# A change to a kernel

A Trainium2 kernel in raw Bass. Each change is traced through the code before it is run; then its result is given, and at the end why.

## The inputs

From the reference program:

~~~python
kernel_name = 'mk_sandwich_d2_jaxref_r8_24cd88'
~~~

The reference program's inputs, by name, type and shape:

~~~text
L0_attn_x: float32 [4, 512, 256]
L0_attn_w_qkv: float32 [6144, 256]
L0_attn_w_o: float32 [256, 2048]
L0_ffn_ln_w: float32 [256]
L0_ffn_ff_ln_w: float32 [256]
L0_ffn_wq: float32 [256, 2048]
L0_ffn_wk: float32 [256, 512]
L0_ffn_wv: float32 [256, 512]
L0_ffn_wo: float32 [2048, 256]
L0_ffn_wg: float32 [256, 16]
L0_ffn_w1: float32 [16, 256, 256]
L0_ffn_w3: float32 [16, 256, 256]
L0_ffn_w2: float32 [16, 256, 256]
L1_attn_ln_q_g: float32 [256]
L1_attn_ln_q_b: float32 [256]
L1_attn_Wq: float32 [256, 256]
L1_attn_bq: float32 [256]
L1_attn_ln_kv_g: float32 [256]
L1_attn_ln_kv_b: float32 [256]
L1_attn_Wkv: float32 [256, 512]
L1_attn_bkv: float32 [512]
L1_attn_ln_h_g: float32 [16]
L1_attn_ln_h_b: float32 [16]
L1_attn_Wo: float32 [256, 256]
L1_attn_bo: float32 [256]
L1_ffn_gate_w: float32 [16, 256]
L1_ffn_w_gate_up: float32 [16, 256, 352]
L1_ffn_w_down: float32 [16, 176, 256]
L1_ffn_shared_gate_up: float32 [256, 704]
L1_ffn_shared_down: float32 [352, 256]
~~~

## The kernel

This version passes the check below. Parts that the changes do not touch are left out, as marked.

~~~python
import numpy as np
from contextlib import ExitStack
import concourse.bass as bass
from concourse import mybir
F32 = mybir.dt.float32
F32R = mybir.dt.float32r
ALU = mybir.AluOpType
ACT = mybir.ActivationFunctionType
AX = mybir.AxisListType
ds = bass.ds
IOA = bass.IndirectOffsetOnAxis
I32 = mybir.dt.int32
U32 = mybir.dt.uint32
P = 128
BATCH, SEQ, DIM = 4, 512, 256
TOKENS = BATCH * SEQ
TILES = TOKENS // P
TB = SEQ // P
KD = DIM // P
EPS = 1e-5
A_HEADS, A_HD, WINDOW = 16, 128, 64
A_SPAN = P + WINDOW
A_SCALE = float(1.0 / np.sqrt(A_HD))
NEG = -1e30
EXPERTS, SHARED, TOP_K = 16, 2, 4
M0_HIDDEN, M1_HIDDEN = 256, 176
class Chain:
    def __init__(self, eng, sem):
        self.eng, self.sem, self.n, self.base = eng, sem, 0, 0
# ... lines 30 to 33 left out
    def wait(self, mark=None):
        self.eng.wait_ge(self.sem, self.n + self.base if mark is None else mark)
class Core:
# ... lines 37 to 39 left out
    def sb(self, name, shape, dt=F32):
        return self.ctx.enter_context(self.nc.sbuf_tensor(name, shape, dt))
    def sem(self, name):
        self.sems.append(self.nc.alloc_semaphore(name=name))
        return self.sems[-1]
    def free_semaphores(self):
# ... lines 46 to 52 stand in the diff
        def sb(name, shape, dt=F32):
            return st.enter_context(nc.sbuf_tensor(name, shape, dt))
# ... lines 55 to 65 stand in the diff
        pt = sb("a_pt", [P, TB, A_SPAN])
        ot = sb("a_ot", [P, 2, TOKENS])
        p_q, p_k, p_v = pb("p_q", [P, SEQ]), pb("p_k", [P, SEQ]), pb("p_v", [P, SEQ])
        p_s = pb("p_s", [P, 2, SEQ])
        p_t, p_t2 = pb("p_t", [P, SEQ]), pb("p_t2", [P, SEQ])
# ... lines 71 to 78 stand in the diff
        s_v = sem("a_s_v")
        s_sc = sem("a_s_sc")
        s_mx = sem("a_s_mx")
        s_exp = sem("a_s_exp")
# ... lines 83 to 91 left out
        s_d = sem("a_s_d")
        def on(eng, sem_, value):
            if not isinstance(value, int) or value > 0:
                eng.wait_ge(sem_, value)
# ... lines 96 to 121 stand in the diff
                if isinstance(i, int):
                    return 0 <= i * U + u - back < PAIRS * U
# ... lines 124 to 149 stand in the diff
                    on(pe, s_mx, n)
                    if out_of(u) is not None and alive(i, u, 3):
                        pe.wait_ge(s_ya, outs_before(i, u) + 1)
                    for t in range(TB):
                        lo = WINDOW if t == 0 else 0
                        mm = pe.matmul(scores[:, t // 2, t % 2, lo:A_SPAN], q_r[:, u % 2, t * P:(t + 1) * P],
                                       k_r[:, u % 2, t * P - WINDOW + lo:(t + 1) * P], start=True, stop=True)
                    mm.then_inc(s_sc, 1)
                def turn(i, u):
                    n, slot = i * U + u - 2, u % 2
                    pe.wait_ge(s_pn, n + 1)
                    on(pe, s_pto, n)
                    for t in range(TB):
                        pe.transpose(p_t[:, t * P:(t + 1) * P], s_m[:, slot, t, WINDOW:A_SPAN], c.ident[:, :])
                    for t in range(1, TB):
                        mm = pe.transpose(p_t2[0:WINDOW, t * P:(t + 1) * P], s_m[:, slot, t, 0:WINDOW], c.ident[:, :])
# ... lines 166 to 177 stand in the diff
                    n, b = i * U + u - 3, out_of(u)
                    done = outs_before(i, u)
                    on(pe, s_ya, done)
                    pe.wait_ge(s_wo, (i + (0 if u >= 3 else -1)) * 16 + 16)
                    pe.wait_ge(s_ot, n + 1)
                    pe.wait_ge(s_mx, n + 3 if alive(i, u, 0) else PAIRS * U)
                    for t in range(TB):
                        for slot in range(2):
                            tok = b * SEQ + t * P
                            mm = pe.matmul(yps[:, t // 2, t % 2, :], ot[:, slot, tok:tok + P], wo[:, slot, :],
                                           start=(slot == 0), stop=(slot == 1))
                    mm.then_inc(s_y, 1)
                def step(i, u):
                    if alive(i, u, 0):
                        qk(i, u, 0, p_q)
                        qk(i, u, 1, p_k)
                    if out_of(u) is not None and alive(i, u, 3):
# ... lines 195 to 201 stand in the diff
                    if alive(i, u, 0):
                        scores_of(i, u)
                passes(pe, step)
            @block.scalar
            def _(act):
                def turned(i, u):
                    n = i * U + u - 2
                    act.wait_ge(s_tr, n + 1)
                    on(act, s_ov, n)
                    act.activation(pt[:, :, 0:P], p_t[:, :].rearrange("p (t n) -> p t n", t=TB), ACT.Copy)
                    act.activation(pt[WINDOW:P, 0:TB - 1, P:A_SPAN],
                                   p_t2[0:WINDOW, P:].rearrange("p (t n) -> p t n", t=TB - 1)[:, :, 0:WINDOW],
# ... lines 214 to 222 stand in the diff
                    slot, b = v // BATCH, v % BATCH
                    act.wait_ge(s_ov, n + 1)
                    if slot == 0:
                        on(act, s_y, i * BATCH - BATCH + b + 1)
                    act.activation(ot[:, slot, b * SEQ:(b + 1) * SEQ], p_o[:, :], ACT.Copy).then_inc(s_ot, 1)
                def exp(i, u):
                    n = i * U + u
# ... lines 230 to 232 left out
                        x = act.activation(s_m[:, u % 2, t, lo:], s_m[:, u % 2, t, lo:], ACT.Exp, bias=nmx[:, u % 2, t:t + 1],
                                           scale=A_SCALE, accum_out=den[:, u % 2, t:t + 1])
                    x.then_inc(s_exp, 1)
# ... lines 236 to 253 stand in the diff
                    dve.tensor_tensor(prod[0:H, 2 * j + 1, :], bank[H:P, :], c.sinA[H:P, :], ALU.mult)
                    dve.tensor_tensor(prod[H:P, 2 * j + 1, :], bank[0:H, :], c.sinA[0:H, :], ALU.mult).then_inc(s_prod, 1)
                def mask(i, u):
                    n = i * U + u
                    dve.wait_ge(s_sc, n + 1)
                    on(dve, s_tr, n - 1)
# ... lines 260 to 267 left out
                def inverse(i, u):
                    n, slot = i * U + u - 1, (u - 1) % 2
                    dve.wait_ge(s_exp, n + 1)
                    on(dve, s_pn, n - 1)
                    dve.reciprocal(rden[:, slot, :], den[:, slot, :]).then_inc(s_rd, 1)
# ... lines 273 to 279 left out
                def step(i, u):
                    if alive(i, u, 0):
                        rope(i, u, 0, p_q)
                    if alive(i, u, 1):
                        inverse(i, u)
                    if alive(i, u, 0):
                        rope(i, u, 1, p_k)
                    if out_of(u) is not None and alive(i, u, 3):
                        add_y(i, u)
                    if alive(i, u, 0):
                        mask(i, u)
                dve.memset(c.Y[:, :, :], 0.0)
                dve.memset(s_m[:, :, 0, 0:WINDOW], 0.0)
                dve.memset(pt[0:WINDOW, :, P:A_SPAN], 0.0).then_inc(s_z, 1)
# ... lines 294 to 296 left out
            def _(pool):
                def rope(i, u, j, dst):
                    n = i * U + u
                    pool.wait_ge(s_prod, 2 * n + 1 + j)
                    on(pool, s_sc, n - 1)
                    pool.tensor_tensor(dst[:, u % 2, :], prod[:, 2 * j, :], prod[:, 2 * j + 1, :], ALU.add).then_inc(s_rope, 1)
                def normalise(i, u):
                    n, slot = i * U + u - 1, (u - 1) % 2
                    pool.wait_ge(s_rd, n + 1)
                    pool.tensor_tensor(s_m[:, slot, :, :], s_m[:, slot, :, :],
                                       rden[:, slot, :].rearrange("p (t o) -> p t o", o=1).to_broadcast([P, TB, A_SPAN]),
                                       ALU.mult).then_inc(s_pn, 1)
                def step(i, u):
                    if alive(i, u, 0):
                        rope(i, u, 0, q_r)
                    if alive(i, u, 1):
# ... lines 313 to 318 stand in the diff
def skewed(steps):
    for at in range(min(steps), GROUPS + max(steps)):
        for level in sorted(steps):
            if 0 <= at - level < GROUPS:
                steps[level](at - level)
def norm_stage(nc, c, name, x_dram=None, add=None, residual=True, post=None, outs=(), out_dram=None,
               fetch=None, store=None, keep=None, acc=None, gate=None,
               rows_in=None, base=False):
    with ExitStack() as st:
        def sb(n, shape, dt=F32):
            return st.enter_context(nc.sbuf_tensor(f"{name}_{n}", shape, dt))
        def sem(n):
            return c.sem(f"{name}_{n}")
# ... lines 332 to 335 left out
        sdy, sdx, sdn = sb("sdy", [P, TILES]), sb("sdx", [P, TILES]), sb("sdn", [P, TILES])
        rsy, rsx, rsn = sb("rsy", [P, TILES]), sb("rsx", [P, TILES]), sb("rsn", [P, TILES])
        p_t = [st.enter_context(nc.psum_tensor(f"{name}_pt{i}", [P, SEQ], F32)) for i in range(4)]
# ... lines 339 to 345 stand in the diff
        s_sum = [sem(f"sum_loaded{g}") for g in range(GROUPS)] if acc else None
        part = [c.Y if not base else sb("part0", [P, TILES, DIM]), sb("part1", [P, TILES, DIM])] if acc else None
        s_base, = sems(base, "base_added")
# ... lines 349 to 354 left out
        s_hi, = sems(split, "high_part")
# ... lines 356 to 362 left out
        with nc.Block() as block:
            @block.sync
            def _(sp):
                if x_dram is not None:
                    for g in range(GROUPS):
                        sp.dma_start(c.X[:, g * TB:(g + 1) * TB, :],
                                     x_dram[g].rearrange("(t p) d -> p t d", p=P)).then_inc(s_ld, 16)
                        sp.wait_ge(s_ld, 16 * (g + 1))
                if acc:
                    for g in range(GROUPS):
                        for dst, src in zip(part, acc):
                            sp.dma_start(dst[:, g * TB:(g + 1) * TB, :], rows_of(src, g)).then_inc(s_sum[g], 16)
# ... lines 375 to 389 left out
            def _(dve):
# ... lines 391 to 410 left out
                def scaled(src, mv, rs, ready, dst, done):
                    def do(g):
                        dve.wait_ge(ready, g + 1)
                        for t in tiles(g):
                            x = dve.tensor_scalar(dst(t), src[:, t, :], mv[:, t, 0:1], rs[:, t:t + 1],
                                                  ALU.subtract, ALU.mult)
                        x.then_inc(done, 1)
                    return do
# ... lines 419 to 425 stand in the diff
                                x = dve.scalar_tensor_tensor(lo[:, k, g * SEQ:(g + 1) * SEQ], p_t[2 * (g % 2) + k][:, :],
                                                             1.0 if scale is None else scale[:, k:k + 1],
                                                             hi[:, k, g * SEQ:(g + 1) * SEQ].bitcast(F32),
                                                             ALU.mult, ALU.subtract)
                            continue
                        for k in range(KD):
                            to, src = dst[:, k, g * SEQ:(g + 1) * SEQ], p_t[2 * (g % 2) + k][:, :]
# ... lines 433 to 439 left out
                steps = {}
# ... lines 441 to 445 left out
                if has_y:
                    if base:
                        steps[-1] = add_base
                    steps[0] = stats(c.Y, sty, s_sty, y_ready)
                    steps[1] = mean(sty, s_sty, mvy, s_mvy)
                    steps[3] = inverse(sdy, s_sdy, rsy, s_rsy)
                    steps[4] = scaled(c.Y, mvy, rsy, s_rsy, lambda t: c.Y[:, t, :], s_yn)
# ... lines 453 to 484 left out
            def _(act):
# ... lines 486 to 504 left out
                def rms_rows(g):
                    act.wait_ge(s_rsn, g + 1)
                    for t in tiles(g):
                        x = act.activation(src_rows(t), c.XN[:, t, :], ACT.Copy, scale=rsn[:, t:t + 1])
                    x.then_inc(s_rows, 1)
                def norm(g):
                    act.wait_ge(s_scr, TB * (g + 1))
                    a, b = g * TB, (g + 1) * TB
# ... lines 513 to 519 stand in the diff
                                                   ACT.Copy, scale=1.0 if scale is None else scale[:, k:k + 1])
                            x.then_inc(s_hi, 1)
                def store_rows(g):
                    act.wait_ge(s_rows if post else s_xn, g + 1)
                    src = rows[:, g, :, :] if post else c.XN[:, g * TB:(g + 1) * TB, :]
                    act.dma_start(rows_of(store, g), src).then_inc(c.s_stored, 16)
                steps = {}
                if store is not None:
                    steps[17] = store_rows
                if has_y:
                    steps[2] = root(mvy, s_mvy, sdy, s_sdy)
                if has_xn:
                    steps[8] = root(mvx, s_mvx, sdx, s_sdx)
                if post == "rms":
                    steps[11], steps[12], steps[15] = squares, rms, rms_rows
                if post == "ln":
                    steps[11], steps[12] = squares, norm
                    steps[13] = root(mvn, s_mvn, sdn, s_sdn)
                skewed(steps)
            def logits(pe, g):
# ... lines 540 to 542 left out
                for t in tiles(g):
                    for k in range(KD):
                        x = pe.matmul(c.p_lg[:, t * EXPERTS:(t + 1) * EXPERTS], c.HT[:, k, t * P:(t + 1) * P], c.gw[:, k, :],
# ... lines 546 to 563 left out
B_HEADS, B_KV, B_HD = 32, 8, 64
B_PAIRS = B_KV // 2
B_REP = B_HEADS // B_KV
B_UNITS = B_PAIRS * B_REP
def attention1(nc, c, w_dram, wo_dram, cos_dram, sin_dram):
    ITEMS = 2 * TB
# ... lines 570 to 573 left out
    VLAG = CLAG + 1
    TOTAL = B_UNITS * ITEMS
    LOADS = {}
# ... lines 577 to 587 left out
    with ExitStack() as st:
        def sb(name, shape, dt=F32):
            return st.enter_context(nc.sbuf_tensor("b_" + name, shape, dt))
        def pb(name):
            return st.enter_context(nc.psum_tensor("b_" + name, [P, SEQ], F32))
        def sem(name):
            return c.sem("b_" + name)
# ... lines 595 to 599 left out
        v_s = sb("v", [P, TB, B_PAIRS * P])
# ... lines 601 to 606 left out
        pt = sb("pt", [P, 2, 2, TB, SEQ])
        ot_halves = (c.Y[:, :, :].rearrange("p (m a) d -> p m (a d)", a=2), sb("ot", [P, B_UNITS // 2, SEQ]))
        p_proj, p_s, p_t = [pb("pj0"), pb("pj1")], [pb("s0"), pb("s1")], [pb("t0"), pb("t1")]
        p_o, p_y = pb("o"), pb("y")
        p_s.append(p_y)
        s_w, s_z, s_h = sem("weights"), sem("zeros"), sem("h_copied")
        s_proj, s_prod, s_rope, s_kp = sem("projected"), sem("read"), sem("rotated"), sem("k_padded")
# ... lines 614 to 622 left out
        with nc.Block() as block:
            @block.sync
            def _(sp):
                sp.dma_start(w[:, :, :, :, :], w_dram).then_inc(s_w, 16)
                sp.dma_start(cos[:, :], cos_dram).then_inc(s_w, 16)
                sp.dma_start(sin[:, :], sin_dram).then_inc(s_w, 16)
                sp.dma_start(wo[:, :, :], wo_dram).then_inc(s_w, 16)
                sp.wait_ge(s_w, 64)
            @block.tensor
            def _(pe):
                def project(b, kind, m, part=None):
                    at = LOADS[kind, m]
                    bank = p_proj[at % 2]
                    if part != 1:
                        pe.wait_ge(s_prod, b * NPROJ + (at - 1 if at > 0 else 0))
# ... lines 638 to 644 left out
                    if part != 0:
                        x.then_inc(s_proj, 1)
# ... lines 647 to 678 left out
                pe.wait_ge(s_w, 64)
                pe.wait_ge(s_z, 1)
                with pe.Fori(0, BATCH) as b:
# ... lines 682 to 686 left out
                    for g in range(TOTAL + VLAG + TB):
# ... lines 688 to 697 left out
                        at = g - ITEMS - VLAG
# ... lines 699 to 708 left out
            def _(act):
# ... lines 710 to 716 left out
                def copy_out(b, m):
                    act.wait_ge(s_ov, b * B_UNITS + m + 1)
                    act.activation(ot(m, slice(0, SEQ)), p_o[:, :], ACT.Copy).then_inc(s_ot, 1)
                with act.Fori(0, BATCH) as b:
                    act.wait_ge(s_y, b * TB)
                    x = act.activation(h[:, :, :], c.HT[:, :, ds(b * SEQ, SEQ)], ACT.Copy).then_inc(s_h, 1)
                    pad(b, 0)
                    for g in range(TOTAL + CLAG):
                        if g >= CLAG and item(g - CLAG)[1] == 0:
# ... lines 726 to 729 left out
                            act.activation(pt[:, m % 2, 0, 0:t + 1, t * P:(t + 1) * P],
                                           p_t[(g - CLAG) % 2][:, 0:keys(t)].rearrange("p (k n) -> p k n", n=P),
                                           ACT.Copy).then_inc(s_pa, 1)
# ... lines 733 to 744 left out
            def _(dve):
                def read(b, kind, m, part=None):
                    at = LOADS[kind, m]
                    bank = p_proj[at % 2]
                    if part != 1:
                        dve.wait_ge(s_proj, b * NPROJ + at + 1)
                    if kind == "v":
                        dve.tensor_copy(v_s[:, m, :], bank[:, :]).then_inc(s_prod, 1)
# ... lines 753 to 755 left out
                    if part != 1:
                        dve.wait_ge(s_rope, b * NROPE + at - TB)
# ... lines 758 to 764 left out
                dve.wait_ge(s_w, 64)
# ... lines 766 to 803 left out
            def _(pool):
                def add(b, kind, m):
                    at = LOADS[kind, m] - TB
# ... lines 807 to 830 left out
TOP_K = 4
# ... lines 832 to 848 left out
def moe(nc, c, name, hidden, const_dram, rows_dram, acc_dram, fetch, s_wm, gain, grouped, shared_dram=None):
    HC = 2 * hidden
    WC = KD * HC + 2 * DIM
    HALF = hidden // 2
    with ExitStack() as st:
        def sb(n, shape, dt=F32):
            return st.enter_context(nc.sbuf_tensor(f"{name}_{n}", shape, dt))
        def sem(n):
            return c.sem(f"{name}_{n}")
# ... lines 858 to 882 left out
        CHUNK = LISTS // CHUNKS
# ... lines 884 to 912 left out
        bank = [c.p_lg] + [st.enter_context(nc.psum_tensor(f"{name}_p{i}", [P, SEQ], F32)) for i in range(1, 8)]
# ... lines 914 to 934 left out
        with nc.Block() as block:
            @block.sync
            def _(sp):
# ... lines 938 to 943 left out
                sp.dma_start(rows_dram[0:TOKENS, DIM:RCOLS].rearrange("(t p) e -> p t e", p=P), wt[:, :, :]).then_inc(s_gain, 16)
                sp.wait_ge(s_gain, 16)
            @block.tensor
            def _(pe):
# ... lines 948 to 955 left out
                def lists(i):
                    pe.wait_ge(s_la, i + 1)
                    pe.wait_ge(s_lb, i + 1)
                    for n in range(i * CHUNK, (i + 1) * CHUNK):
                        at = n % (2 * CHUNK)
# ... lines 961 to 971 left out
                def gate_up(j):
# ... lines 973 to 982 left out
                    at = None if own else weights_at(b)
                    for k in range(KD):
                        if own:
                            lhs, rhs = c.HT[:, k, b // 2 * P:(b // 2 + 1) * P], ws[:, b % 2, k * HC:(k + 1) * HC]
                        else:
                            lhs, rhs = x_t[:, b % 2, k, :], wm[:, ds(at + k * HC, HC)]
# ... lines 989 to 1028 left out
                at = {0: gate_up(0)}
# ... lines 1030 to 1044 left out
            def _(act):
# ... lines 1046 to 1048 left out
                def part_b(i, q):
                    at = (i % 2) * CHUNK + q * TOP_K
# ... lines 1051 to 1086 left out
                def copy_a(j):
# ... lines 1088 to 1090 left out
                    act.activation(a_t[0:HALF, j % 2, :, :].rearrange("p m n -> p (m n)"), p_a[j % 2][0:HALF, 0:2 * P],
                                   ACT.Copy).then_inc(s_at_own, 1)
                def copy_y(j):
# ... lines 1094 to 1101 left out
                    act.activation(out, p_y[group[j] % 2][:, 0:DIM], ACT.Copy).then_inc(s_ye, 1)
# ... lines 1103 to 1105 left out
                def routing(step):
                    if step == (3 if shared else 0):
                        act.wait_ge(s_dl, 1)
                        act.activation(ex[:, :, :], ex[:, :, :], ACT.Exp).then_inc(s_ex, 1)
                        act.activation(less[:, :], cst[:, M_TOK:M_TOK + TILES], ACT.Copy, scale=-1.0).then_inc(s_less, 1)
# ... lines 1111 to 1127 left out
                act.activation(ones[:, :], cst[:, M_SEG + 1:M_SEG + 2].to_broadcast([P, P]), ACT.Copy).then_inc(s_one, 1)
                act.activation(tri[:, :], cst[:, M_TRI:M_TRI + P], ACT.Copy).then_inc(s_one, 1)
# ... lines 1130 to 1149 left out
            def _(pool):
# ... lines 1151 to 1161 left out
                pool.tensor_tensor(ex[:, :, :], lg[:, :, :], top8[:, :, 0:1].to_broadcast(full), ALU.subtract).then_inc(s_dl, 1)
# ... lines 1163 to 1174 left out
                for i in range(SPACED):
                    pool.tensor_tensor(l_d[i], block_numbers(), block_of(CHUNKS - SPACED + i), ALU.subtract).then_inc(s_ld, 1)
# ... lines 1177 to 1193 left out
            def _(dve):
# ... lines 1195 to 1247 left out
                def positions():
# ... lines 1249 to 1252 left out
                    more = cmp[:, 0:EXPERTS * 15].rearrange("p (e j) -> p e j", e=EXPERTS)
# ... lines 1254 to 1363 left out
C_HEADS, C_HD = 16, 16
C_SLOT = 64
C_PAIRS = C_HEADS // 2
def attention2(nc, c, wq_dram, wkv_dram, wo_dram, bias_dram, bo_dram, gain_dram, cos_dram, sin_dram):
# ... lines 1368 to 1372 left out
    NP = N1 // 2
    GROUP = 8
    TURN = 3
# ... lines 1376 to 1378 left out
    QUADS = 3
    with ExitStack() as st:
        def sb(name, shape, dt=F32):
            return st.enter_context(nc.sbuf_tensor("c_" + name, shape, dt))
        def sem(name):
            return c.sem("c_" + name)
        first = st.enter_context(nc.psum_tensor("c_first", [P, 4, SEQ], F32))
        bank = [first[:, i, :] for i in range(4)]
        bank += [st.enter_context(nc.psum_tensor(f"c_bank{i}", [P, SEQ], F32)) for i in range(4, 8)]
# ... lines 1388 to 1402 left out
        v_s = sb("v", [P, TB, C_HEADS, 2 * C_HD])
        nm = sb("nm", [P, TB, C_HEADS])
        pt = sb("pt", [P, QUADS, 4, SEQ])
# ... lines 1406 to 1408 left out
        s_w, s_z, s_g, s_h = sem("weights"), sem("zeros"), sem("gains"), sem("h_copied")
        s_p, s_z0, s_scaled = sem("times_gain"), sem("first_zeros"), sem("scaled")
        s_tab, s_proj, s_qk, s_ab, s_r, s_sum = (sem(n) for n in ("tables", "proj", "qk", "products", "rotated", "sum"))
# ... lines 1412 to 1427 left out
        with nc.Block() as block:
            @block.sync
            def _(sp):
                for dst, src in ((wq[:, :, :], wq_dram), (wkv[:, :, :], wkv_dram), (wo[:, :, :], wo_dram),
# ... lines 1432 to 1435 left out
                    sp.dma_start(dst, src).then_inc(s_w, 16)
                sp.wait_ge(s_w, 128)
            @block.tensor
            def _(pe):
                def prep(b):
                    def proj(t):
# ... lines 1442 to 1449 left out
                        x.then_inc(s_proj, 1)
# ... lines 1451 to 1465 left out
                def passes(b):
# ... lines 1467 to 1469 left out
                    for step in range(STEPS):
                        if step >= GROUP and step % GROUP == TURN and step <= NP + TURN:
                            grp = step // GROUP - 1
                            slot = (step - max(step - NP, 0) + grp) % 2
# ... lines 1474 to 1480 left out
                        if f < NP:
                            grp, t, j = f // GROUP, f % GROUP // 2, f // GROUP * 2 + f % 2
                            slot = (f + turned_before(f)) % 2
# ... lines 1484 to 1542 left out
                pe.wait_ge(s_w, 128)
# ... lines 1544 to 1549 left out
            def _(act):
# ... lines 1551 to 1578 left out
                def passes(b):
                    for step in range(STEPS):
                        if step % GROUP == 0 and step and step <= NP:
                            grp = step // GROUP - 1
                            act.wait_ge(s_nm, b * NP + step)
                            act.activation(stack_q[:, :, 4 * grp:4 * grp + 4, 48:49].bitcast(F32R),
                                           nm[:, :, 4 * grp:4 * grp + 4].rearrange("p t (h o) -> p t h o", o=1),
                                           ACT.Copy).then_inc(s_nh, 1)
                        if step % GROUP == TURN and GROUP <= step <= NP + TURN:
                            grp = step // GROUP - 1
                            slot = (step - max(step - NP, 0) + grp) % 2
                            act.wait_ge(s_tr2, b * 4 + grp + 1)
                            act.activation(qt[:, 2 * grp:2 * grp + 2, :], first[:, 2 * slot:2 * slot + 2, :],
                                           ACT.Copy).then_inc(s_q2, 1)
                        g = step - SECOND
                        if 0 <= g < NP:
                            for n in (2 * g, 2 * g + 1):
# ... lines 1596 to 1598 left out
                                act.activation(pt[:, n // 4 % QUADS, n % 4, :], bank[4 + n % 3][:, :], ACT.Exp).then_inc(s_ex, 1)
                def finish(b):
                    def copied(t):
# ... lines 1602 to 1605 left out
                        act.activation(a_f[:, t % 2, :, :].rearrange("p k n -> p (k n)"), bank[4 + t % 2][:, 0:DIM],
                                       ACT.Copy).then_inc(s_af, 1)
                    tiles_of([(3, copied)])
                act.wait_ge(s_w, 128)
# ... lines 1610 to 1619 left out
            def _(dve):
                def prep(b):
# ... lines 1622 to 1627 left out
                    def products(t):
                        n = b * TB + t
                        dve.wait_ge(s_proj, n + 1)
# ... lines 1631 to 1673 left out
                def passes(b):
                    for step in range(STEPS):
                        f, grp = step, step // GROUP - 1
                        if f < NP:
                            t, j = f % GROUP // 2, f // GROUP * 2 + f % 2
                            slot = (f + max(0, (f - TURN) // GROUP)) % 2
# ... lines 1680 to 1682 left out
                        if step % GROUP == 1 and 0 <= grp < 4:
                            heads_ = slice(4 * grp, 4 * grp + 4)
                            dve.wait_ge(s_nh, b * 4 + grp + 1)
                            dve.tensor_tensor(stack_q[:, :, heads_, 49:50].bitcast(F32R),
                                              nm[:, :, heads_].rearrange("p t (h o) -> p t h o", o=1),
                                              stack_q[:, :, heads_, 48:49], ALU.subtract).then_inc(s_nl, 1)
                        m = step - SECOND - LAG
                        if m >= 0 and m % GROUP == GROUP - 1:
# ... lines 1691 to 1693 left out
                            dve.tensor_copy(o_s[:, grp, :], bank[7][:, :]).then_inc(s_oe, 1)
# ... lines 1695 to 1717 left out
                dve.memset(v_s[:, :, :, C_HD:], 1.0).then_inc(s_z0, 1)
# ... lines 1719 to 1721 left out
                dve.wait_ge(s_w, 128)
# ... lines 1723 to 1727 left out
            def _(pool):
# ... lines 1729 to 1732 left out
                def prep(b):
# ... lines 1734 to 1736 left out
                    def normed(t):
                        n = b * TB + t
                        x = qk[:, t, :].rearrange("p (i h n) -> p i h n", i=2, n=C_HD)
                        for step, (op, sig) in enumerate(((ALU.mult, s_p), (ALU.add, s_n))):
# ... lines 1741 to 1743 left out
                    def low(t):
                        n = b * TB + t
                        pool.wait_ge(s_hi, n + 1)
                        for i, (stack, at, place) in enumerate(((stack_q, t, 2), (stack_k, t % 2, 1))):
                            src = qk[:, t, i * DIM:(i + 1) * DIM].rearrange("p (h n) -> p h n", n=C_HD)
                            x = pool.tensor_tensor(stack[:, at, :, place * C_HD:(place + 1) * C_HD].bitcast(F32R), src,
                                                   stack[:, at, :, 0:C_HD], ALU.subtract)
# ... lines 1751 to 1754 left out
                copy_h(0)
                with pool.Fori(0, BATCH - 1) as b:
                    prep(b)
                    pool.wait_ge(s_proj, b * TB + TB)
# ... lines 1759 to 1765 stand in the diff
        c = Core(nc, st)
        rows0 = nc.dram_tensor("rows0", (ROWS, RCOLS), F32).ap()
        acc0 = [nc.dram_tensor(f"acc0_{i}", (ROWS, DIM), F32).ap() for i in range(2)]
        acc1 = [nc.dram_tensor(f"acc1_{i}", (ROWS, DIM), F32).ap() for i in range(2)]
# ... lines 1770 to 1775 left out
        def load(name, pairs, eps=False, apart=()):
            loaded = c.sem(name)
            with nc.Block() as block:
                @block.sync
                def _(sp):
                    for dst, src in pairs:
                        sp.dma_start(dst, src).then_inc(loaded, 16)
                    sp.wait_ge(loaded, 16 * len(pairs))
                    for dst, src in apart:
                        sp.dma_start(dst, src).then_inc(c.s_zero, 16)
# ... lines 1786 to 1788 left out
                        dve.memset(c.eps[:, :], EPS)
        with ExitStack() as raw:
            c.HT = raw.enter_context(nc.sbuf_tensor("HT", [P, KD, TOKENS], F32))
# ... lines 1792 to 1804 stand in the diff
                c.maskB = scope.enter_context(nc.sbuf_tensor("maskB", [P, SEQ], F32))
                c.rowsB = scope.enter_context(nc.sbuf_tensor("rowsB", [P, 2], F32))
                load("constants_b", ((c.maskB[:, :], b_mask), (c.rowsB[:, :], b_rows)))
                attention1(nc, c, b_w, b_wo, b_cos, b_sin)
                c.free_semaphores()
        with ExitStack() as split:
            c.HT = split.enter_context(nc.sbuf_tensor("HT0", [P, KD, TOKENS], F32))
            wc = KD * 2 * M0_HIDDEN + 2 * DIM
            c.WM = split.enter_context(nc.sbuf_tensor("WM0", [P, EXPERTS * wc], F32))
# ... lines 1814 to 1816 left out
            c.gw = split.enter_context(nc.sbuf_tensor("gate0", [P, KD, EXPERTS], F32))
            c.p_lg = split.enter_context(nc.psum_tensor("logits0", [P, SEQ], F32))
            c.s_lg, c.s_gw = c.sem("m0_logits"), c.sem("m0_gate_w")
            def fetch(sp, g):
                n = EXPERTS // GROUPS
                sp.dma_start(c.WM[:, g * n * wc:(g + 1) * n * wc].rearrange("p (e n) -> p e n", e=n),
                             m0_w[g * n:(g + 1) * n].rearrange("e p n -> p e n")).then_inc(s_wm[g], 16)
            norm_stage(nc, c, "n2", residual=False, post="rms", outs=((c.HT, ff_ln_w, None),), fetch=fetch, store=rows0,
                       keep=acc0[0], gate=m0_gate, rows_in=c.Y[:, :, :].rearrange("p (g t) d -> p g t d", g=GROUPS))
            moe(nc, c, "m0", M0_HIDDEN, m_const, rows0, acc0, fetch, s_wm, ff_ln_w, False)
            c.free_semaphores()
        with ExitStack() as two:
            c.HTq, c.HTkv = (two.enter_context(nc.sbuf_tensor(n, [P, KD, TOKENS], F32)) for n in ("HTq", "HTkv"))
            norm_stage(nc, c, "n3", add="acc", acc=acc0, post="ln", outs=((c.HTq, q_g, q_b), (c.HTkv, kv_g, kv_b)))
            attention2(nc, c, c_wq, c_wkv, c_wo, c_bias, c_bo, c_gain, c_cos, c_sin)
            c.free_semaphores()
        with ExitStack() as split:
            c.HT = split.enter_context(nc.sbuf_tensor("HT1", [P, KD, TOKENS], F32))
# ... lines 1835 to 1840 left out
            c.p_lg = split.enter_context(nc.psum_tensor("logits1", [P, SEQ], F32))
# ... lines 1842 to 1856 left out
def tables():
# ... lines 1858 to 1865 left out
    half = B_HD // 2
    inv = (f(1.0) / f(150000.0) ** (np.arange(half, dtype=f) / f(half))).astype(f)
    ang = (pos[:, None] * inv[None, :]).T
    b_cos = np.concatenate([np.cos(ang)] * 4, 0)
    b_sin = np.concatenate([np.sin(ang), np.sin(ang), -np.sin(ang), -np.sin(ang)], 0)
    key = np.arange(P)[None, :]
    b_mask = np.concatenate([np.zeros((P, SEQ - P), f), np.where(key <= query, 0, -NEG).astype(f)], 1)
    of_a = (np.arange(P) // half % 2 == 0).astype(f)
    b_rows = np.stack([of_a, 1 - of_a], 1)
    steps = np.linspace(0.0, 1.0, C_HD // 2, dtype=f)
    freq = ((f(8000.0 / 200.0) ** steps).astype(f) * f(200.0) / f(1000.0)).astype(f)
    freq = (f(200.0) * freq / f(1000.0)).astype(f)
    ang = (pos[:, None] * freq[None, :]).reshape(TB, P, -1).transpose(1, 0, 2)
# ... lines 1879 to 1884 left out
    m_const[:, M_DUMP] = TOKENS + 1 + np.arange(P)
    expert = np.arange(EXPERTS)
    before = (expert[None, :] < expert[:, None]).astype(f)[None]
    return {"ident": np.eye(P, dtype=f), "a_cos": a_cos, "a_sin": a_sin, "a_mask": a_mask, "b_cos": b_cos, "b_sin": b_sin,
            "b_mask": b_mask, "b_rows": b_rows, "c_cos": np.cos(ang), "c_sin": np.sin(ang), "before": before,
            "m_const": m_const, "zeros": np.zeros((ROWS, RCOLS), f)}
# ... lines 1891 to 1897 stand in the diff
        return np.concatenate([a[:, :h], b[:, :h], a[:, h:], b[:, h:]], 1)
    q = i["L0_ffn_wq"].reshape(DIM, B_HEADS, B_HD)
    k, v = (i[n].reshape(DIM, B_KV, B_HD) for n in ("L0_ffn_wk", "L0_ffn_wv"))
    pairs = []
    for p in range(B_PAIRS):
        a, b = 2 * p, 2 * p + 1
        cols = [interleave(k[:, a], k[:, b]), np.concatenate([v[:, a], v[:, b]], 1)]
        cols += [interleave(q[:, B_REP * a + j], q[:, B_REP * b + j]) for j in range(B_REP)]
        pairs.append(np.stack(cols))
    d["b_w"] = np.stack(pairs).reshape(B_PAIRS, 2 + B_REP, KD, P, P).transpose(3, 2, 0, 1, 4)
    d["b_wo"] = i["L0_ffn_wo"].reshape(B_PAIRS, 2, B_REP, B_HD, DIM).transpose(1, 3, 0, 2, 4).reshape(P, B_UNITS, DIM)
    w13 = np.concatenate([i["L0_ffn_w1"], i["L0_ffn_w3"]], 2).reshape(EXPERTS, KD, P, 2 * M0_HIDDEN)
    w2 = i["L0_ffn_w2"].reshape(EXPERTS, 2, P, DIM)
    d["m0_w"] = np.concatenate([w13[:, 0], w13[:, 1], w2[:, 0], w2[:, 1]], 2)
    d["m0_gate"] = half_rows(i["L0_ffn_wg"])
    d["c_wq"], d["c_wkv"], d["c_wo"] = (half_rows(i["L1_attn_" + n]) for n in ("Wq", "Wkv", "Wo"))
    d["c_bias"] = np.concatenate([i["L1_attn_bq"], i["L1_attn_bkv"]])[None]
    d["c_bo"] = i["L1_attn_bo"][None]
    d["c_gain"] = np.concatenate([i["L1_attn_ln_h_g"], i["L1_attn_ln_h_b"]])[None]
    n = M1_HIDDEN
    gu, sgu = i["L1_ffn_w_gate_up"], i["L1_ffn_shared_gate_up"]
    def experts(w13, w2):
        k = len(w2)
        w13 = w13.reshape(k, KD, P, 2 * n)
        room = np.zeros((k, P - n // 2, DIM), f)
        low, high = (np.concatenate([w2[:, m * (n // 2):(m + 1) * (n // 2)], room], 1) for m in range(2))
        return np.concatenate([w13[:, 0], w13[:, 1], low, high], 2)
    d["m1_w"] = experts(gu, i["L1_ffn_w_down"])
    halves = [np.concatenate([sgu[:, m * n:(m + 1) * n], sgu[:, (2 + m) * n:(3 + m) * n]], 1) for m in range(2)]
    d["m1_shared"] = experts(np.stack(halves), i["L1_ffn_shared_down"].reshape(2, n, DIM)).transpose(1, 0, 2)
    d["m1_gate"] = half_rows(i["L1_ffn_gate_w"].T)
# ... lines 1929 to 1935 stand in the diff
    import concourse.bacc as _bacc
    from concourse import mybir as _mybir
    from concourse.bass_utils import run_bass_kernel_spmd as _run
# ... lines 1939 to 1942 left out
    for name in _INS:
# ... lines 1944 to 1946 left out
    args.append(nc.dram_tensor("out_dram", (BATCH, SEQ, DIM), F32, kind="ExternalOutput").ap())
    sandwich(nc, *args)
    r = _run(nc, [arrays], core_ids=[0])
    return r.results[0]["out_dram"]
~~~

## The check

Each version is built for the chip and then run in the instruction-level simulator with its race detector on. The run must end, and the outputs must be finite and agree with the reference within bounds. A version can fail by a data race, a semaphore race, a deadlock, NaN or inf, wrong values, a read of memory that it has not written, or a refusal by the build. The simulator fills memory that was never written with NaN and refuses most reads of bytes that still belong to an earlier tile. The race detector takes semaphore waits and drains, with what follows from them, as order. Queue order serves between TensorE's matmuls and transposes, except in the row-tile case below; on another engine it does not order a compute instruction's write after an earlier compute instruction's read, whatever the distance. It also counts as data races, when nothing orders them, two engines on one PSUM bank and 32-partition quadrant, reads included; two matmuls from different row tiles of one tiling mode into one bank and quadrant; and two Pool instructions in which different Q7 cores both read or both write the same 16 partitions, the cores being counted from each operand's start partition. A wait on an engine's compute instruction covers its earlier compute instructions. Most reads of SBUF or PSUM bytes last written under another tensor's name are refused, padding included.

## Change 1, to the kernel above

~~~diff
--- before.py
+++ after.py
@@ -46,7 +46,7 @@
         self.nc.clear_and_free_semaphores(self.sems)
         self.nc.all_engine_barrier()
         self.sems = []
-def attention0(nc, c, w_dram, wo_dram):
+def attention0(nc, c, wa_dram, wb_dram, wo_dram):
     PAIRS = A_HEADS // 2
     U = 2 * BATCH
     with ExitStack() as st:
@@ -55,11 +55,12 @@
         def pb(name, shape, dt=F32):
             return st.enter_context(nc.psum_tensor(name, shape, dt))
         sem = c.sem
-        w = sb("a_w", [P, 2, KD, 3, P])
+        raw_a, raw_b = sb("a_wa", [P, KD, 4, P]), sb("a_wb", [P, KD, 2, P])
         wo = sb("a_wo", [P, 2, DIM])
         q_r = sb("a_q", [P, 2, SEQ])
         k_r = sb("a_k", [P, 2, SEQ])
-        v_s = sb("a_v", [P, 4, TB, A_HD])
+        w_a, w_b = sb("a_wa_parts", [P, 2, KD, 4, P], F32R), sb("a_wb_parts", [P, 2, KD, 2, P], F32R)
+        v_s = sb("a_v", [P, 2, BATCH, TB, A_HD])
         prod = sb("a_prod", [P, 4, SEQ])
         s_m = sb("a_s", [P, 2, TB, A_SPAN])
         mx, nmx, den, rden = (sb("a_" + n, [P, 2, TB]) for n in ("mx", "nmx", "den", "rden"))
@@ -71,8 +72,9 @@
         p_o = pb("p_o", [P, SEQ])
         scores = p_s[:, :, 0:2 * A_SPAN].rearrange("p a (b n) -> p a b n", b=2)
         yps = p_s[:, :, :].rearrange("p a (b n) -> p a b n", b=2)
-        s_w = [sem("a_s_w_even"), sem("a_s_w_odd")]
+        s_wa, s_wb = sem("a_s_wa"), sem("a_s_wb")
         s_wo = sem("a_s_wo")
+        s_hi_a, s_lo_a, s_hi_b, s_lo_b = sem("a_s_wa_high"), sem("a_s_wa_low"), sem("a_s_wb_high"), sem("a_s_wb_low")
         s_proj = sem("a_s_proj")
         s_rope = sem("a_s_rope")
         s_prod = sem("a_s_prod")
@@ -96,26 +98,30 @@
         with nc.Block() as block:
             @block.sync
             def _(sp):
-                def load_w(h, slot):
-                    sp.dma_start(w[:, slot, :, :, :], w_dram[ds(h, 1)].rearrange("o p k j n -> (o p) k j n")).then_inc(s_w[slot], 16)
+                def load_a(i):
+                    sp.dma_start(raw_a[:, :, :, :], wa_dram[ds(i, 1)].rearrange("o p k j n -> (o p) k j n")).then_inc(s_wa, 16)
+                def load_b(i):
+                    sp.dma_start(raw_b[:, :, :, :], wb_dram[ds(i, 1)].rearrange("o p k j n -> (o p) k j n")).then_inc(s_wb, 16)
                 def load_wo(h):
                     sp.dma_start(wo[:, :, :], wo_dram[ds(h, 2)].rearrange("o p n -> p o n")).then_inc(s_wo, 16)
-                load_w(0, 0)
-                load_w(1, 1)
+                load_a(0)
+                load_b(0)
                 load_wo(0)
                 with sp.Fori(1, PAIRS) as i:
-                    sp.wait_ge(s_proj, i * (3 * U) - 3 * BATCH)
-                    load_w(i * 2, 0)
-                    sp.wait_ge(s_proj, i * (3 * U))
-                    load_w(i * 2 + 1, 1)
+                    sp.wait_ge(s_lo_a, i)
+                    load_a(i)
+                    sp.wait_ge(s_lo_b, i)
+                    load_b(i)
                     sp.wait_ge(s_y, i * BATCH)
                     load_wo(i * 2)
             def passes(eng, step):
                 for u in range(U):
                     step(0, u)
-                with eng.Fori(1, PAIRS) as i:
+                with eng.Fori(1, PAIRS - 1) as i:
                     for u in range(U):
                         step(i, u)
+                for u in range(U):
+                    step(PAIRS - 1, u)
                 for u in range(3):
                     step(PAIRS, u)
             def alive(i, u, back):
@@ -124,26 +130,37 @@
                 return True
             def out_of(u):
                 return (u - 3) % U - BATCH if (u - 3) % U >= BATCH else None
+            def projected(i, u):
+                return i * (3 * U) + (4 * u if u < BATCH else 2 * u + 2 * BATCH)
+            def more(i):
+                return not isinstance(i, int) or i + 1 < PAIRS
             def outs_before(i, u):
                 return i * BATCH + min(u, 3) - 3
             @block.tensor
             def _(pe):
+                def three(out, lhs, rhs, k):
+                    for n, (a, b) in enumerate(((0, 0), (0, 1), (1, 0))):
+                        mm = pe.matmul(out, lhs(a), rhs(b), start=(k == 0 and n == 0), stop=(k == KD - 1 and n == 2))
+                    return mm
                 def qk(i, u, j, bank):
-                    n, slot, b = i * U + u, u // BATCH, u % BATCH
-                    on(pe, s_w[slot], i * 16 + 16)
+                    n, b = i * U + u, u % BATCH
+                    w = w_a if u < BATCH else w_b
+                    if j == 0 and b == 0:
+                        pe.wait_ge(s_lo_a if u < BATCH else s_lo_b, i + 1)
                     on(pe, s_prod, 2 * n - 1 + j)
                     for k in range(KD):
-                        mm = pe.matmul(bank[:, :], w[:, slot, k, j, :], c.HT[:, k, b * SEQ:(b + 1) * SEQ],
-                                       start=(k == 0), stop=(k == KD - 1))
+                        mm = three(bank[:, :], lambda a: w[:, a, k, j, :], lambda a: c.HTp[a][:, k, b * SEQ:(b + 1) * SEQ], k)
                     mm.then_inc(s_proj, 1)
                 def v(i, u):
-                    n, slot, b = i * U + u, u // BATCH, u % BATCH
-                    on(pe, s_v, n)
-                    for t in range(TB):
-                        for k in range(KD):
-                            mm = pe.matmul(p_v[:, t * P:(t + 1) * P], c.HT[:, k, b * SEQ + t * P:b * SEQ + (t + 1) * P],
-                                           w[:, slot, k, 2, :], start=(k == 0), stop=(k == KD - 1))
-                    mm.then_inc(s_proj, 1)
+                    b = u
+                    for half in range(2):
+                        on(pe, s_v, i * U + 2 * b + half)
+                        for t in range(2):
+                            at = b * SEQ + (2 * half + t) * P
+                            for k in range(KD):
+                                mm = three(p_v[:, t * 2 * P:(t + 1) * 2 * P], lambda a: c.HTp[a][:, k, at:at + P],
+                                           lambda a: w_a[:, a, k, 2:4, :], k)
+                        mm.then_inc(s_proj, 1)
                 def scores_of(i, u):
                     n = i * U + u
                     pe.wait_ge(s_rope, 2 * n + 2)
@@ -166,12 +183,13 @@
                     mm.then_inc(s_tr, 1)
                 def values(i, u):
                     n = i * U + u - 2
-                    pe.wait_ge(s_v, n + 1)
+                    slot, b = (u - 2) % U // BATCH, (u - 2) % BATCH
+                    pe.wait_ge(s_v, i * U + 2 * b + 2 - (U if u < 2 else 0))
                     on(pe, s_ot, n)
                     pe.wait_ge(s_pto, n + 1)
                     for t in range(TB):
                         width = P if t == TB - 1 else A_SPAN
-                        mm = pe.matmul(p_o[:, t * P:t * P + width], v_s[:, (u - 2) % 4, t, :], pt[:, t, 0:width],
+                        mm = pe.matmul(p_o[:, t * P:t * P + width], v_s[:, slot, b, t, :], pt[:, t, 0:width],
                                        start=(t == 0), stop=(t == TB - 1), skip_group_check=True)
                     mm.then_inc(s_ov, 1)
                 def out_proj(i, u):
@@ -195,7 +213,7 @@
                         out_proj(i, u)
                     if alive(i, u, 2):
                         turn(i, u)
-                    if alive(i, u, 0):
+                    if alive(i, u, 0) and u < BATCH:
                         v(i, u)
                     if alive(i, u, 2):
                         values(i, u)
@@ -214,9 +232,19 @@
                                    ACT.Copy).then_inc(s_pto, 1)
                 def copy_v(i, u):
                     n = i * U + u
-                    act.wait_ge(s_proj, 3 * n + 3)
                     on(act, s_ov, n - 3)
-                    act.activation(v_s[:, u % 4, :, :].rearrange("p t n -> p (t n)"), p_v[:, :], ACT.Copy).then_inc(s_v, 1)
+                    for half in range(2):
+                        act.wait_ge(s_proj, projected(i, u) + 3 + half)
+                        act.activation(v_s[:, :, u, 2 * half:2 * half + 2, :],
+                                       p_v[:, :].rearrange("p (t h n) -> p h t n", t=2, h=2), ACT.Copy).then_inc(s_v, 1)
+                def high_a(i):
+                    act.wait_ge(s_wa, i * 16 + 16)
+                    on(act, s_proj, i * (3 * U) - 2 * BATCH)
+                    act.activation(w_a[:, 0, :, :, :], raw_a[:, :, :, :], ACT.Copy).then_inc(s_hi_a, 1)
+                def high_b(i):
+                    act.wait_ge(s_wb, i * 16 + 16)
+                    on(act, s_proj, i * (3 * U))
+                    act.activation(w_b[:, 0, :, :, :], raw_b[:, :, :, :], ACT.Copy).then_inc(s_hi_b, 1)
                 def copy_out(i, u):
                     n = i * U + u - 2
                     v = (u - 2) % U
@@ -236,18 +264,24 @@
                 def step(i, u):
                     if alive(i, u, 2):
                         turned(i, u)
-                    if alive(i, u, 0):
+                    if alive(i, u, 0) and u < BATCH:
                         copy_v(i, u)
                     if alive(i, u, 2):
                         copy_out(i, u)
                     if alive(i, u, 0):
                         exp(i, u)
+                    if u == 5 and more(i):
+                        high_a(i + 1)
+                    if u == 1 and alive(i, u, 0) and (not isinstance(i, int) or i > 0):
+                        high_b(i)
+                high_a(0)
+                high_b(0)
                 passes(act, step)
             @block.vector
             def _(dve):
                 def rope(i, u, j, bank):
                     n = i * U + u
-                    dve.wait_ge(s_proj, 3 * n + 1 + j)
+                    dve.wait_ge(s_proj, projected(i, u) + 1 + j)
                     on(dve, s_rope, 2 * n - 1 + j)
                     dve.tensor_tensor(prod[:, 2 * j, :], bank[:, :], c.cosA[:, :], ALU.mult)
                     H = P // 2
@@ -313,6 +347,20 @@
                         normalise(i, u)
                     if alive(i, u, 0):
                         rope(i, u, 1, k_r)
+                    if u == 5 and more(i):
+                        low_a(i + 1)
+                    if u == 1 and alive(i, u, 0) and (not isinstance(i, int) or i > 0):
+                        low_b(i)
+                def low_a(i):
+                    pool.wait_ge(s_hi_a, i + 1)
+                    pool.tensor_tensor(w_a[:, 1, :, :, :], raw_a[:, :, :, :], w_a[:, 0, :, :, :].bitcast(F32),
+                                       ALU.subtract).then_inc(s_lo_a, 1)
+                def low_b(i):
+                    pool.wait_ge(s_hi_b, i + 1)
+                    pool.tensor_tensor(w_b[:, 1, :, :, :], raw_b[:, :, :, :], w_b[:, 0, :, :, :].bitcast(F32),
+                                       ALU.subtract).then_inc(s_lo_b, 1)
+                low_a(0)
+                low_b(0)
                 pool.wait_ge(s_z, 1)
                 passes(pool, step)
 GROUPS = TILES // TB
@@ -339,7 +387,7 @@
         final = out_dram is not None
         has_y = residual and x_dram is None
         has_xn = residual and not final
-        split = any(isinstance(o[0], tuple) for o in outs)
+        split = any(isinstance(o[0], list) for o in outs)
         def sems(used, *names):
             return [sem(n) if used else None for n in names]
         s_ld, = sems(x_dram is not None, "loaded")
@@ -419,7 +467,7 @@
                 def copy_out(g):
                     dve.wait_ge(s_tr, g + 1)
                     for dst, scale, shift in outs:
-                        if isinstance(dst, tuple):
+                        if isinstance(dst, list):
                             dve.wait_ge(s_hi, g + 1)
                             hi, lo = dst
                             for k in range(KD):
@@ -513,7 +561,7 @@
                     act.activation(c.NORM[:, a:b], c.NORM2[:, a:b], ACT.Sqrt).then_inc(s_sq, 1)
                 def high_part(g):
                     for dst, scale, shift in outs:
-                        if isinstance(dst, tuple):
+                        if isinstance(dst, list):
                             act.wait_ge(s_tr, g + 1)
                             for k in range(KD):
                                 x = act.activation(dst[0][:, k, g * SEQ:(g + 1) * SEQ], p_t[2 * (g % 2) + k][:, :],
@@ -1759,7 +1807,7 @@
                     copy_h(b + 1)
                 prep(BATCH - 1)
         nc.disable_value_cache = False
-def sandwich(nc, x, a_w, a_wo, b_w, b_wo, b_cos, b_sin, m0_w, m0_gate, c_wq, c_wkv, c_wo, c_bias, c_bo, c_gain,
+def sandwich(nc, x, a_wa, a_wb, a_wo, b_w, b_wo, b_cos, b_sin, m0_w, m0_gate, c_wq, c_wkv, c_wo, c_bias, c_bo, c_gain,
              c_cos, c_sin, m1_w, m1_shared, m1_gate, ident, a_cos, a_sin, a_mask, b_mask, b_rows, before, scales, m_const, zeros,
              out):
     with ExitStack() as st:
@@ -1792,13 +1840,14 @@
             with ExitStack() as scope:
                 c.cosA, c.sinA = (scope.enter_context(nc.sbuf_tensor(n, [P, SEQ], F32)) for n in ("cosA", "sinA"))
                 c.maskA = scope.enter_context(nc.sbuf_tensor("maskA", [P, A_SPAN], F32))
+                c.HTp = [scope.enter_context(nc.sbuf_tensor(f"HT_part{i}", [P, KD, TOKENS], F32R)) for i in range(2)]
                 load("constants_a", ((c.ident[:, :], ident), (c.cosA[:, :], a_cos), (c.sinA[:, :], a_sin),
                                      (c.maskA[:, :], a_mask), (c.scales[:, :, :], scales)), eps=True,
                      apart=((acc0[1], zeros[:, 0:DIM]), (acc0[0][TOKENS:ROWS], zeros[TOKENS:ROWS, 0:DIM]),
                             (rows0[TOKENS:ROWS], zeros[TOKENS:ROWS]), (acc1[0], zeros[:, 0:DIM]),
                             (acc1[1], zeros[:, 0:DIM])))
-                norm_stage(nc, c, "n0", x_dram=x, outs=((c.HT, None, None),))
-                attention0(nc, c, a_w, a_wo)
+                norm_stage(nc, c, "n0", x_dram=x, outs=((c.HTp, None, None),))
+                attention0(nc, c, a_wa, a_wb, a_wo)
                 c.free_semaphores()
             norm_stage(nc, c, "n1", post="rms", outs=((c.HT, ln_w, None),))
             with ExitStack() as scope:
@@ -1891,7 +1940,9 @@
 def layout(i):
     f = np.float32
     d = {"x": i["L0_attn_x"]}
-    d["a_w"] = i["L0_attn_w_qkv"].reshape(3, A_HEADS, A_HD, KD, P).transpose(1, 4, 3, 0, 2)
+    qkv = i["L0_attn_w_qkv"].reshape(3, A_HEADS // 2, 2, A_HD, KD, P).transpose(1, 5, 4, 2, 0, 3)
+    d["a_wa"] = np.concatenate([qkv[:, :, :, 0, 0:2], qkv[:, :, :, :, 2]], 3)
+    d["a_wb"] = qkv[:, :, :, 1, 0:2]
     d["a_wo"] = i["L0_attn_w_o"].T.reshape(A_HEADS, A_HD, DIM)
     def interleave(a, b):
         h = B_HD // 2
@@ -1929,7 +1980,7 @@
     vectors = ("L0_ffn_ln_w", "L0_ffn_ff_ln_w", "L1_attn_ln_q_g", "L1_attn_ln_q_b", "L1_attn_ln_kv_g", "L1_attn_ln_kv_b")
     d["scales"] = np.stack([i[v].reshape(KD, P) for v in vectors]).transpose(2, 0, 1)
     return d
-_INS = ["x", "a_w", "a_wo", "b_w", "b_wo", "b_cos", "b_sin", "m0_w", "m0_gate", "c_wq", "c_wkv", "c_wo", "c_bias",
+_INS = ["x", "a_wa", "a_wb", "a_wo", "b_w", "b_wo", "b_cos", "b_sin", "m0_w", "m0_gate", "c_wq", "c_wkv", "c_wo", "c_bias",
         "c_bo", "c_gain", "c_cos", "c_sin", "m1_w", "m1_shared", "m1_gate", "ident", "a_cos", "a_sin", "a_mask", "b_mask",
         "b_rows", "before", "scales", "m_const", "zeros"]
 def kernel(**inputs):
~~~

### Trace

1. The hunks in order:
 - `attention0` takes `wa_dram, wb_dram`.
 - `a_w` becomes `raw_a`, `raw_b`, `w_a`, `w_b` (the last two F32R, high and low parts); `v_s` becomes [P, 2, BATCH, TB, A_HD].
 - `s_w` becomes `s_wa`, `s_wb`, plus `s_hi_a`, `s_lo_a`, `s_hi_b`, `s_lo_b`.
 - SP gets `load_a`/`load_b`; `passes` peels the last pair; `projected` and `more` are new.
 - PE: `three`, `qk`, and `v` in two halves for both heads; `values` indexes `v_s` anew.
 - ACT: `copy_v` in halves, `high_a`, `high_b`. DVE: `rope` waits on `projected`. Pool: `low_a`, `low_b`.
 - `norm_stage`: three tests change from `tuple` to `list`.
 - `sandwich`: `c.HTp`, a list of two F32R tensors, is the output of stage "n0". `layout` and `_INS` follow.

2. Space. Attention0 weights: raw_a 4096 + raw_b 2048 + w_a 8192 + w_b 4096 = 18432 bytes against 6144 before. `v_s` goes from 8192 to 16384. `HTp` adds 32768. Growth is 53248 bytes per partition. The printed attention0 buffers total about 77 KiB, with HT and HTp about 125 KiB; X, Y and XN at 16 KiB each give about 173 KiB, and the tables about 5 KiB more. The Trainium skill's SBUF page gives about 208 KiB usable. Remaining constants are in left-out lines, so the total is not exact, but it is not near the limit on what is printed. The printed PSUM allocations do not change.

3. Projection counts. For u < 4 a step makes 2 `qk` and 2 `v` increments, so 4; for u ≥ 4 it makes 2. A pair makes 16 + 8 = 24 = 3*U. `projected(i, 3)` = 24i+12 and `projected(i, 4)` = 24i + 8 + 8 = 24i+16, `projected(i, 7)` = 24i+22. `rope` waits +1 and +2, `copy_v` +3 and +4. PE's order in `step` is q, k, then v halves. The counts agree.

4. V buffers. Does `copy_v` overwrite values still in use? At pair i, b, it waits `s_ov` ≥ n-3, so units up to n-4 are finished. The last reader of `v_s[:, 1, b]` in the preceding pair is unit (i-1)*8+4+b = n-4. Closed. `v` half h waits `s_v` ≥ 8i+2b+h, which is every earlier copy of the bank. `values` at u=0 of pair 1 reads unit 6: slot 1, b 2; its wait is 8+4+2-8 = 6, and the copies of b=2 in pair 0 are increments 5 and 6. Closed. PE blocks in half 1 until ACT copies half 0; ACT at the same step needs `s_tr`, and `turn` stands before `v` in PE's step. No cycle there.

5. Weight parts. `high_a(i+1)` at u=5 waits `s_proj` ≥ 24(i+1)-16 = 24i+8, since `high_a(j)` subtracts 2*BATCH. Correction: 2*BATCH is 8, so with j=i+1 the value is 24i+16, the end of all u<4 projections of pair i. That protects `w_a`. `low_a` waits on `s_hi_a`, so its write follows too, and PE waits `s_lo_a` ≥ i+1, which implies the high part. `high_b(i)` waits 24i, the end of pair i-1. SP reloads `raw_a` only after `s_lo_a` ≥ i, when both readers are through. One DMA is in flight per semaphore.

6. SP order. For i=2 it has first waited `s_y` ≥ 4, met at step (1,2), then issues `load_a(2)`; `high_a(2)` is at step (1,5). `load_b(2)` needs `s_lo_b` ≥ 2, from step (1,1). The last, `high_a(7)`, comes in trip 6 of `Fori(1, PAIRS - 1)`; the peeled pair 7 has `more(7)` false. Closed.

7. Operands. `w_a[:, a, k, 2:4, :]` has 256 moving columns, into 256 columns of one bank; each group closes before the next start clears bits. All F32R operands of `three` have F32R tensors as producers' outputs. Whether the builder objects to a three-dimensional moving operand against a flat output cannot be told; the element counts match.

8. Now `HTp`: who writes it? Stage "n0" is called with `outs=((c.HTp, None, None),)`. `isinstance(o[0], list)` is true, so `split` is True and `s_hi` exists. On DVE, `copy_out(g)` takes `if isinstance(dst, list):` and runs `dve.wait_ge(s_hi, g + 1)`. The first trip waits for `s_hi` ≥ 1 before it writes `lo`.

9. Who increments `s_hi`? The only printed increment is `x.then_inc(s_hi, 1)` in ACT's `high_part(g)`, which also writes `dst[0]`. Is `high_part` put in ACT's `steps`? From `steps = {}` on, the entries are `steps[17] = store_rows`, `steps[2]` under `has_y`, `steps[8]` under `has_xn`, `steps[11], steps[12], steps[15]` for "rms", and 11, 12, 13 for "ln"; then `skewed(steps)`.

10. Could a left-out line hold it? The hunk at old line 513 fixes `def high_part` at 514 and the activation at 519. Counting on: `x.then_inc(s_hi, 1)` 521, `store_rows` 522 to 525, `steps = {}` 526, the entries 527 to 537, `skewed(steps)` 538, `def logits` 539. The next mark begins at 540. So nothing is left out between the definition and `skewed`, and none of the hunks adds an entry. Earlier left-out lines 486 to 504 hold other helpers; a call hidden in one of them is not seen.

11. For "n0", `x_dram` is given, so `has_y` is False, `has_xn` is True, `post` and `store` are None. ACT runs `steps = {8: root}` for the four groups and ends. DVE's `copy_out(0)` then waits on `s_hi` ≥ 1 with no increment to come. The old call passed `c.HT`, a single tensor, so `split` was False and the missing entry did not matter.

12. Weighing: steps 3 to 6 close, so attention0 itself looks sound. The first stage comes before it, and on every schedule DVE waits there for ever, with the block never ending. A build refusal over a new operand shape is the smaller alternative. The forecast is a hang in stage "n0", at DVE's wait on `s_hi`.

Verdict before the run: it deadlocks (chance of passing: 5 in 100).

### Result

The version deadlocked.

~~~text
DeadlockException: Deadlock detected!
simulate(): machine quiescent with 23 timeline(s) still parked — deadlock:
  core 0 I-162: parked on SemWait { wait: SyncWait { sync_type: semaphore, id: 110, ant_name: Some("n0_high_part"), wait_mode: sem_ge_imm, wait_value: Some(1), wait_reg: None }, receive_overhead_ns: 7 }
  core 0 I-210: parked on SemWait { wait: SyncWait { sync_type: semaphore, id: 109, ant_name: Some("n0_copied"), wait_mode: sem_ge_imm, wait_value: Some(1), wait_reg: None }, receive_overhead_ns: 29 }
  core 0 I-234: parked on SemWait { wait: SyncWait { sync_type: semaphore, id: 97, ant_name: Some("barrier_Pool_Activation_PE_DVE_SP_release"), wait_mode: sem_ge_imm, wait_value: Some(1), wait_reg: None }, receive_overhead_ns: 4 }
[cut]
~~~

## Trying a fix

Steps 9 to 11 of the trace found this fault: I-162 is parked on `n0_high_part` ≥ 1, and I-210 on `n0_copied` ≥ 1 behind it. ACT must schedule `high_part` for split stages; level 16 follows every `root` call of "n0".

~~~diff
--- before.py
+++ after.py
@@ -579,4 +579,6 @@
                 if has_xn:
                     steps[8] = root(mvx, s_mvx, sdx, s_sdx)
+                if split:
+                    steps[16] = high_part
                 if post == "rms":
                     steps[11], steps[12], steps[15] = squares, rms, rms_rows
~~~

Each group now writes `dst[0]` and raises `s_hi` once before DVE reads the same PSUM banks, so both parked waits can end. All four `root` calls precede the first `high_part`, so no cycle is expected between ACT and DVE. The build already accepted the tensors and shapes. The remaining risk is a race or a wrong value in attention0, which the hang hid; its printed counts close. Chance of passing: 87 in 100.

The patched version passed the check.

The run confirms that the added entry ends the hang; the patched version was not run on a chip. The patch cures the fault by supplying the missing producer, adds no order beyond the wait already written, and gives up no part of the change. For "n0" another level above the `root` calls, such as 12, would likely serve, but DVE's levels are left out. Placing I-210 "behind it" also rests on left-out lines.

## Why change 1 failed

A wait for at least a count ends only if an instruction that is actually issued supplies the increment; defining `high_part` issues nothing. The rule comes from the code and the message. Before the change "n0" was given `c.HT`, a single tensor, so `split` was False and DVE never took that branch. A chip would hang too: the Trainium skill's page on debugging hangs names unsatisfiable semaphore waits as a usual cause (not run).

The trace in hindsight. Steps 8 to 11 decided it, with the count showing that no left-out line stands between `high_part` and `skewed(steps)`. Step 5 first says "24(i+1)-16 = 24i+8"; 2*BATCH is 8, so the value is 24i+16, as the step itself then corrects. Step 2 rested partly on left-out lines for its space total, and step 10 left open a call hidden among earlier helpers; the message shows that no increment came. That the failing version reached the simulator settles step 7's doubt about the build. The patched version, which adds only the step entry, bears out steps 3 to 6 in the simulator.

To carry over. When a change turns on a dormant branch, whether by a new argument or by an altered condition, check that the producer of each semaphore the branch waits on is actually entered in its engine's schedule, not merely defined.
